# A change to a kernel

A Trainium2 kernel in Tile. Each change is traced through the code before it is run; then its result is given, and at the end why.

## The inputs

From the reference program:

~~~python
kernel_name = 'mk_seq_postln_d1_jaxref_r4_21fde0'
_drawn_inputs = setup_inputs
def setup_inputs(seed: int=0):
    np.random.seed(seed)
    _w = jnp.asarray
    def _L0_attn_setup():
        import jax, jax.numpy as jnp
        import numpy as np
        D_MODEL = 512
        NUM_HEADS = 16
        HEAD_DIM = D_MODEL // NUM_HEADS
        def _rotary(x, head_dim):
            T = x.shape[-2]
            pos = jnp.arange(T, dtype=jnp.float32)[:, None]
            dim = jnp.arange(head_dim // 2, dtype=jnp.float32)[None, :]
            angle = pos * (1.0 / jnp.power(10000.0, 2.0 * dim / head_dim))
            cos = jnp.cos(angle)
            sin = jnp.sin(angle)
            x1 = x[..., :head_dim // 2]
            x2 = x[..., head_dim // 2:]
            return jnp.concatenate([x1 * cos - x2 * sin, x2 * cos + x1 * sin], axis=-1)
        key = jax.random.key(seed)
        ks = jax.random.split(key, 9)
        B, T, D, H, HD = (2, 512, D_MODEL, NUM_HEADS, HEAD_DIM)
        s = 1.0 / np.sqrt(D)
        return {'x': jax.random.normal(ks[0], (B, T, D), jnp.float32), 'Wq': jax.random.normal(ks[1], (D, D), jnp.float32) * s, 'bq': jnp.zeros((D,), jnp.float32), 'Wk': jax.random.normal(ks[2], (D, HD), jnp.float32) * s, 'bk': jnp.zeros((HD,), jnp.float32), 'Wv': jax.random.normal(ks[3], (D, HD), jnp.float32) * s, 'bv': jnp.zeros((HD,), jnp.float32), 'Wo': jax.random.normal(ks[4], (D, D), jnp.float32) * s, 'bo': jnp.zeros((D,), jnp.float32)}
    _L0_attn_in = _L0_attn_setup()
    def _L0_ffn_setup():
        import jax, jax.numpy as jnp
        import numpy as np
        EPS = 1e-08
        def _quantize(w):
            gamma = jnp.mean(jnp.abs(w))
            return jnp.clip(jnp.round(w / (gamma + EPS)), -1.0, 1.0)
        def _bitlinear(x, w):
            return jnp.matmul(x, _quantize(w).T)
        key = jax.random.key(seed)
        k1, k2, k3, k4 = jax.random.split(key, 4)
        d, h = (512, 1408)
        x = jax.random.normal(k1, (4, 512, d), dtype=jnp.float32)
        w1 = jax.random.normal(k2, (h, d), dtype=jnp.float32)
        w2 = jax.random.normal(k3, (h, d), dtype=jnp.float32)
        w3 = jax.random.normal(k4, (d, h), dtype=jnp.float32)
        return {'x': x, 'w1': w1, 'w2': w2, 'w3': w3}
    _L0_ffn_in = _L0_ffn_setup()
    _d = {'L0_attn_x': _L0_attn_in['x'], 'L0_attn_Wq': _L0_attn_in['Wq'], 'L0_attn_bq': _L0_attn_in['bq'], 'L0_attn_Wk': _L0_attn_in['Wk'], 'L0_attn_bk': _L0_attn_in['bk'], 'L0_attn_Wv': _L0_attn_in['Wv'], 'L0_attn_bv': _L0_attn_in['bv'], 'L0_attn_Wo': _L0_attn_in['Wo'], 'L0_attn_bo': _L0_attn_in['bo'], 'L0_ffn_w1': _L0_ffn_in['w1'], 'L0_ffn_w2': _L0_ffn_in['w2'], 'L0_ffn_w3': _L0_ffn_in['w3']}
    _x0 = _d['L0_attn_x']
    _d['L0_attn_x'] = jax.random.normal(jax.random.fold_in(jax.random.key(seed), 1), (4, 512, 512), dtype=_x0.dtype)
    del _x0
    return _d
def setup_inputs(seed=0):
    import zlib
    import numpy as np
    out = dict(_drawn_inputs(seed))
    spreads = {'L0_attn_bq': (0.0, 0.553),
     'L0_attn_bk': (0.0, 0.764),
     'L0_attn_bv': (0.0, 0.1),
     'L0_attn_bo': (0.0, 0.1)}
    factors = {}
    for name, (base, spread) in spreads.items():
        noise = np.random.default_rng([zlib.crc32(name.encode()), seed]).standard_normal(out[name].shape)
        drawn = base * np.exp(spread * noise) if base else spread * noise
        out[name] = jnp.asarray(drawn.astype(out[name].dtype))
    for name, factor in factors.items():
        out[name] = (out[name] * factor).astype(out[name].dtype)
    return out
~~~

## The kernel

This version passes the check below.

~~~python
from contextlib import ExitStack
import concourse.bass as bass
import concourse.tile as tile
from concourse import mybir
from concourse.bass import ts
from concourse.masks import make_identity
from concourse._compat import with_exitstack
F32 = mybir.dt.float32
F32R = mybir.dt.float32r
BF16 = mybir.dt.bfloat16
AF = mybir.ActivationFunctionType
ALU = mybir.AluOpType
AX = mybir.AxisListType
PSUM = bass.MemoryType.PSUM
DRAM = bass.MemoryType.DRAM
P = 128
HD = 32
HALF = HD // 2
LN_EPS = 1e-5
Q_EPS = 1e-8
@with_exitstack
def postln_block(
    ctx: ExitStack,
    tc: tile.TileContext,
    x: bass.AP,
    xT: bass.AP,
    wq: bass.AP,
    bq: bass.AP,
    wkv: bass.AP,
    bkv: bass.AP,
    wo: bass.AP,
    bo: bass.AP,
    wf: bass.AP,
    cos: bass.AP,
    sin: bass.AP,
    out: bass.AP,
):
    nc = tc.nc
    B, T, D = x.shape
    NC = D // P
    NT = T // P
    NF = wf.shape[1]
    NG = P // HD
    SCALE = 1.0 / float(HD) ** 0.5
    W = 512
    const = ctx.enter_context(tc.tile_pool(name="const", bufs=1))
    small = ctx.enter_context(tc.tile_pool(name="small", bufs=2))
    work = ctx.enter_context(tc.tile_pool(name="work", bufs=2))
    xp = ctx.enter_context(tc.tile_pool(name="xp", bufs=8))
    hp = ctx.enter_context(tc.tile_pool(name="hp", bufs=8))
    wp = ctx.enter_context(tc.tile_pool(name="wp", bufs=4))
    esp = ctx.enter_context(tc.tile_pool(name="esp", bufs=6))
    dram = ctx.enter_context(tc.tile_pool(name="dram", bufs=1, space=DRAM))
    ps_sc = ctx.enter_context(tc.tile_pool(name="ps_sc", bufs=2, space=PSUM))
    ps_acc = ctx.enter_context(tc.tile_pool(name="ps_acc", bufs=1, space=PSUM))
    ps_mm = ctx.enter_context(tc.tile_pool(name="ps_mm", bufs=2, space=PSUM))
    pin = tc.keep_in_program_order
    def mm(out, lhsT, rhs, start, stop):
        tc.keep_in_program_order(nc.tensor.matmul(out, lhsT=lhsT, rhs=rhs, start=start, stop=stop))
    def move(out, in_):
        pin(nc.sync.dma_start(out=out, in_=in_))
    def transpose(out, in_, identity):
        tc.keep_in_program_order(nc.tensor.transpose(out, in_, identity))
    ident = const.tile([P, P], F32, name="ident")
    make_identity(nc, ident)
    ones = const.tile([P, P], F32, name="ones")
    nc.gpsimd.memset(ones, 1.0)
    ones_r = const.tile([P, P], F32R, name="ones_r")
    nc.gpsimd.memset(ones_r.bitcast(F32), 1.0)
    eps_t = const.tile([P, 1], F32, name="eps_t")
    nc.gpsimd.memset(eps_t, LN_EPS)
    wkv_sb = const.tile([P, NC, P], F32, name="wkv_sb")
    wq_sb = const.tile([P, NC, D], F32, name="wq_sb")
    wo_sb = const.tile([P, NC, D], F32, name="wo_sb")
    bq_sb = const.tile([P, NC], F32, name="bq_sb")
    bkv_sb = const.tile([P, 1], F32, name="bkv_sb")
    bo_sb = const.tile([P, D], F32, name="bo_sb")
    cos_sb = const.tile([P, T], F32, name="cos_sb")
    sin_sb = const.tile([P, T], F32, name="sin_sb")
    class Batch:
        pass
    batches = [Batch() for _ in range(B)]
    def load_xT(b):
        batches[b].xT = work.tile([P, NC, T], F32, tag="xT", name="xT", bufs=1)
        for c in range(NC):
            move(batches[b].xT[:, c, :], xT[b, :, c, :])
    move(wkv_sb, wkv.rearrange("(c p) m -> p c m", p=P))
    load_xT(0)
    move(bkv_sb, bkv)
    move(bq_sb, bq)
    move(cos_sb, cos)
    move(sin_sb, sin)
    for c in range(NC):
        move(wq_sb[:, c, :], wq[ts(c, P), :])
    kept = [[dram.tile([P, W], F32R, name=f"w{m}_{f}") for f in range(NF)] for m in range(3)]
    def quantized():
        jobs = [(m, last, f) for m in range(3) for last in (False, True) for f in range(NF)]
        raws, part, hi = {}, {}, {}
        def load(k):
            if k < len(jobs):
                m, _, f = jobs[k]
                raws[k] = wp.tile([P, W], F32, tag="wd", name="raw", bufs=5)
                nc.gpsimd.dma_start(out=raws[k], in_=wf[m, f])
        AHEAD = 3
        for k in range(AHEAD):
            load(k)
        for k, (m, last, f) in enumerate(jobs):
            load(k + AHEAD)
            raw = raws.pop(k)
            if not last:
                if f == 0:
                    part[m] = small.tile([P, NF], F32, tag="part", name="part")
                junk = small.tile([P, W], BF16, tag="sgn", name="junk")
                pin(nc.scalar.activation(junk, raw, AF.Abs, accum_out=part[m][:, f : f + 1]))
                if f == NF - 1:
                    row = small.tile([P, 1], F32, tag="row", name="row")
                    nc.vector.tensor_reduce(row, part[m], AX.X, ALU.add)
                    pg = ps_mm.tile([P, 1], F32, tag="mm", name="pg")
                    mm(pg, ones, row, True, True)
                    gamma = small.tile([P, 1], F32, tag="gamma", name="gamma")
                    nc.vector.tensor_scalar(gamma, pg, 1.0 / (NF * W * P), Q_EPS, ALU.mult, ALU.add)
                    hi[m] = small.tile([P, 1], F32, tag="hi", name="hi")
                    nc.vector.tensor_scalar(hi[m], gamma, 0.5, None, ALU.mult)
            else:
                sgn = small.tile([P, W], BF16, tag="sgn", name="sgn")
                pin(nc.scalar.activation(sgn, raw, AF.Sign, bias=hi[m]))
                q = wp.tile([P, W], F32R, tag="wg", name="q")
                pin(nc.vector.scalar_tensor_tensor(q, raw, hi[m], sgn, ALU.is_gt, ALU.min))
                nc.gpsimd.dma_start(out=kept[m][f].bitcast(F32), in_=q.bitcast(F32))
            yield
    swap = [(i + HALF) % HD for i in range(HD)]
    def rotated(outs, src, bias, r, n, pool):
        w = work.tile([P, T], F32, tag="rot_b", name="w")
        a = work.tile([P, T], F32, tag="rot_c", name="a", bufs=1)
        if pool:
            nc.gpsimd.tensor_tensor(a[0:n], r[0:n], cos_sb[0:n], ALU.mult)
        else:
            nc.vector.scalar_tensor_tensor(a[0:n], src[0:n], bias[0:n], cos_sb[0:n], ALU.add, ALU.mult)
        nc.vector.stream_shuffle(w[0:n], r[0:n], swap)
        nc.vector.tensor_tensor(w[0:n], w[0:n], sin_sb[0:n], ALU.mult)
        for out, rows in outs:
            nc.vector.tensor_tensor(out, a[rows], w[rows], ALU.add)
    def project_in(b):
        s = batches[b]
        n = P - HD
        pk = ps_mm.tile([P, T], F32, tag="mm", name="pk")
        for c in range(NC):
            mm(pk, wkv_sb[:, c, :], s.xT[:, c, :], c == 0, c == NC - 1)
            if c == 1:
                yield -1.8
        kv = work.tile([P, T], F32, tag="rot_a", name="kv")
        nc.scalar.activation(kv, pk, AF.Identity, bias=bkv_sb)
        s.kT = work.tile([P, T], F32, tag="kT", name="kT", bufs=3)
        rotated(
            [(s.kT[0:n], slice(0, n)), (s.kT[n:P], slice(0, HD))], pk, bkv_sb, kv, n, b == 0
        )
        yield 1.8
        s.qT = []
        for c in range(NC):
            while 2 * NC + 2 <= b * NC + c and now - NT * (b * NC + c - 2 * NC - 2) < NT:
                yield 0
            pq = ps_mm.tile([P, T], F32, tag="mm", name="pq")
            for d in range(NC):
                mm(pq, wq_sb[:, d, ts(c, P)], s.xT[:, d, :], d == 0, d == NC - 1)
                if d == 1:
                    yield -1.8
            r = work.tile([P, T], F32, tag="rot_a", name="r")
            nc.scalar.activation(r, pq, AF.Identity, bias=bq_sb[:, c : c + 1])
            s.qT.append(work.tile([P, T], F32, tag="qT", name="qT", bufs=10))
            rotated(
                [(s.qT[c], slice(0, P))], pq, bq_sb[:, c : c + 1], r, P, b == 0
            )
            if c == 0:
                pv = ps_mm.tile([P, NT, HD], F32, tag="mm", name="pv")
                for t in range(NT):
                    transpose(pv[:, t, :], kv[n:P, ts(t, P)], ident[n:P, n:P])
                s.v = work.tile([P, NT, HD], F32, tag="v", name="v", bufs=3)
                nc.scalar.copy(s.v, pv)
            yield 1.8
        if b + 1 < B:
            load_xT(b + 1)
    def maxima(b, c, t):
        s = batches[b]
        if t == 0:
            s.mx[c] = small.tile([P, NG, NT], F32, tag="mx", name="mx")
        for j in range(2):
            ps = ps_sc.tile([P, 2, T], F32, tag="sc", name="ps")
            for i in range(2):
                rows = ts(2 * j + i, HD)
                mm(ps[:, i, :], s.qT[c][rows, ts(t, P)], s.kT[rows, :], True, True)
            with tc.high_priority():
                nc.vector.tensor_reduce(s.mx[c][:, 2 * j : 2 * j + 2, t], ps, AX.X, ALU.max)
    def spread(b, c):
        s = batches[b]
        pm = ps_mm.tile([NG * NT, P], F32, tag="mm", name="pm")
        transpose(pm, s.mx[c].rearrange("p i t -> p (i t)"), ident)
        m = small.tile([NG * NT, 2, P], F32R, tag="m", name="m")
        mH, mL = m[:, 0, :], m[:, 1, :]
        nc.scalar.mul(mH, pm, -1.0)
        nc.vector.scalar_tensor_tensor(mL, pm, -1.0, mH.bitcast(F32), ALU.mult, ALU.subtract)
        s.negm[c] = work.tile([P, T], F32R, tag="negm", name="negm", bufs=3)
        yield
        rows = dram.tile([2, NG, T], F32, tag="rows", name="rows", bufs=3)
        move(rows.rearrange("n i (t k) -> (i t) n k", k=P), m.bitcast(F32))
        yield
        for n in range(2):
            move(s.negm[c].bitcast(F32).rearrange("(i r) k -> i r k", r=HD)[:, n], rows[n])
        yield
    def scores(b, c, t):
        s = batches[b]
        pss = []
        for j in range(2):
            ps = ps_sc.tile([P, 2, T], F32, tag="sc", name="ps")
            pss.append(ps)
            for i in range(2):
                rows = ts(2 * j + i, HD)
                mm(ps[:, i, :], s.kT[rows, ts(t, P)], s.qT[c][rows, :], True, False)
        for j, ps in enumerate(pss):
            for i in range(2):
                rows = slice(HD * (2 * j + i), HD * (2 * j + i) + 2)
                mm(ps[:, i, :], ones_r[rows, :], s.negm[c][rows, :], False, True)
        es = []
        for j, ps in enumerate(pss):
            e = esp.tile([P, 2, T], F32, tag="es", name="es")
            with tc.high_priority():
                nc.scalar.activation(e, ps, AF.Exp, scale=SCALE)
            es.append(e)
        if b > 0:
            if t == 0:
                s.first = es
            elif t == 1:
                s.total = [work.tile([P, 2, T], F32, tag=f"total{j}", name="total", bufs=1) for j in range(2)]
                for j in range(2):
                    nc.gpsimd.tensor_tensor(s.total[j], s.first[j], es[j], ALU.add)
            else:
                for j in range(2):
                    nc.gpsimd.tensor_tensor(s.total[j], s.total[j], es[j], ALU.add)
        return es
    def columns(out, left, right, start, stop):
        for i in range(NG):
            mm(out[ts(i, HD), :], left, right[i // 2][:, i % 2, :], start, stop)
    def weigh(b, c, t, es):
        s = batches[b]
        if t == 0:
            s.acc = ps_acc.tile([P, T], F32, tag="acc", name="acc")
            s.ctxT[c] = work.tile([P, T], F32, tag="ctxT", name="ctxT", bufs=6)
        columns(s.acc, s.v[:, t, :], es, t == 0, t == NT - 1)
        if b == 0:
            if t == 0:
                s.den = ps_acc.tile([P, T], F32, tag="den", name="den")
            columns(s.den, ones[:, 0:HD], es, t == 0, t == NT - 1)
        if t == NT - 1:
            nc.scalar.copy(s.ctxT[c], s.acc)
    def normalize(b, c):
        s = batches[b]
        if b > 0:
            s.den = ps_acc.tile([P, T], F32, tag="den", name="den")
            columns(s.den, ones[:, 0:HD], s.total, True, True)
        sums = work.tile([P, T], F32, tag="sums", name="sums", bufs=1)
        nc.scalar.copy(sums, s.den)
        yield
        flat = [dram.tile([NG, T], F32, tag=f"flat{i}", name="flat", bufs=3) for i in range(2)]
        move(flat[0], sums.rearrange("(i r) k -> i r k", r=HD)[:, 0])
        yield
        few = small.tile([P, NG * T // P], F32, tag="few", name="few")
        move(few, flat[0].rearrange("i (r j) -> (i r) j", r=HD))
        yield
        pin(nc.vector.reciprocal(few, few))
        move(flat[1].rearrange("i (r j) -> (i r) j", r=HD), few)
        yield
        rden = work.tile([P, T], F32, tag="rden", name="rden", bufs=1)
        for i in range(NG):
            move(rden[ts(i, HD), :], flat[1][i].partition_broadcast(HD))
        yield
        pin(nc.vector.tensor_tensor(s.ctxT[c], s.ctxT[c], rden, ALU.mult))
        yield
    def layernorm(hs, mv):
        rstd = small.tile([P, NT], F32, tag="rstd", name="rstd")
        nc.scalar.activation(rstd, mv[:, :, 1], AF.Sqrt, bias=eps_t)
        nc.vector.reciprocal(rstd, rstd)
        shift = small.tile([P, NT], F32, tag="shift", name="shift")
        nc.vector.scalar_tensor_tensor(shift, mv[:, :, 0], -1.0, rstd, ALU.mult, ALU.mult)
        for t, h in enumerate(hs):
            nc.scalar.activation(
                h, h, AF.Identity, bias=shift[:, t : t + 1], scale=rstd[:, t : t + 1]
            )
    def stats(h, mv, t):
        st = small.tile([P, 6], F32, tag="st", name="st", bufs=4)
        nc.vector.bn_stats(st, h)
        nc.vector.bn_aggr(mv[:, t, :], st)
    def load_x(b):
        batches[b].x = []
        for t in range(NT):
            xt = xp.tile([P, D], F32, tag="x", name="xt")
            move(xt, x[b, ts(t, P), :])
            nc.gpsimd.tensor_tensor(xt, xt, bo_sb, ALU.add)
            batches[b].x.append(xt)
    def split(head, tail, whole):
        nc.scalar.copy(head, whole)
        nc.vector.tensor_tensor(tail, whole, head.bitcast(F32), ALU.subtract)
    def load_weight(m, f):
        tag, bufs = ("wd", 5) if m == 2 else ("wg", 4)
        w = wp.tile([P, W], F32R, tag=tag, name=tag, bufs=bufs)
        move(w.bitcast(F32), kept[m][f].bitcast(F32))
        return w
    def project_out(b):
        s = batches[b]
        mv = small.tile([P, NT, 2], F32, tag="mv", name="mv")
        for t in range(NT):
            po = ps_mm.tile([P, D], F32, tag="mm", name="po")
            for c in range(NC):
                mm(po, s.ctxT[c][:, ts(t, P)], wo_sb[:, c, :], c == 0, c == NC - 1)
                if c == 1:
                    yield -1.8
            nc.vector.tensor_tensor(s.x[t], s.x[t], po, ALU.add)
            stats(s.x[t], mv, t)
            if t == NT - 1:
                layernorm(s.x, mv)
            yield 1.8
        ready = slot + 2
        while slot < ready or (b and not batches[b - 1].y_done):
            yield 0
        s.y = [work.tile([P, NC, T], F32R, tag=f"y{i}", name=f"y{i}", bufs=1) for i in range(2)]
        s.y_done = False
        for t in range(NT):
            pt = ps_mm.tile([P, NC, P], F32, tag="mm", name="pt")
            for c in range(NC):
                transpose(pt[:, c, :], s.x[t][:, ts(c, P)], ident)
            split(s.y[0][:, :, ts(t, P)], s.y[1][:, :, ts(t, P)], pt)
            yield 0.9
        s.w = [load_weight(m, 0) for m in range(2)] + [load_weight(0, 1)]
        fill.add(feed_forward(b))
    def feed_forward(b):
        s = batches[b]
        mv = small.tile([P, NT, 2], F32, tag="mv2", name="mv2")
        after = [(m, f) for f in range(NF) for m in range(2)][3:]
        for first in range(0, NF, 4):
            fs = range(first, min(first + 4, NF))
            h, w3 = [], []
            for f in fs:
                ps = []
                for m in range(2):
                    w = s.w.pop(0).rearrange("p (c m) -> p c m", c=NC)
                    if after:
                        s.w.append(load_weight(*after.pop(0)))
                    g = ps_mm.tile([P, T], F32, tag="mm", name="gu")
                    for c in range(NC):
                        for i, part in enumerate(s.y):
                            mm(g, w[:, c, :], part[:, c, :], c == 0 and i == 0, c == NC - 1 and i == 1)
                    ps.append(g)
                    if m == 0:
                        th = work.tile([P, T], F32, tag="th", name="th")
                        nc.scalar.activation(th, g, AF.Tanh, scale=0.5)
                        yield 1.9
                w3.append(load_weight(2, f))
                hw = work.tile([P, T], F32, tag="hw", name="hw")
                nc.vector.scalar_tensor_tensor(hw, th, 1.0, ps[1], ALU.add, ALU.mult)
                parts = [hp.tile([P, T], F32R, tag="h", name=f"h{i}") for i in range(2)]
                split(*parts, hw)
                h.append(parts)
                s.y_done = f == NF - 1
                yield 1.9
            for t in range(NT):
                po = ps_mm.tile([P, D], F32, tag="mm", name="po")
                for n, w in enumerate(w3):
                    for i in range(2):
                        mm(
                            po,
                            h[n][i][:, ts(t, P)],
                            w,
                            n == 0 and i == 0,
                            n == len(w3) - 1 and i == 1,
                        )
                nc.vector.scalar_tensor_tensor(s.x[t], po, 0.5, s.x[t], ALU.mult, ALU.add)
                if fs[-1] == NF - 1:
                    stats(s.x[t], mv, t)
                    if t == NT - 1:
                        layernorm(s.x, mv)
                yield 0.24 * 2 * len(w3)
        for t in range(NT):
            move(out[b, ts(t, P), :], s.x[t])
    class Fill:
        def __init__(self):
            self.gens, self.urgent, self.due, self.turn, self.open = [], [], 0.0, True, None
        def add(self, gen):
            self.gens.append(gen)
        def next_of(self, gens):
            while gens:
                length = next(gens[0], None)
                if length is not None:
                    self.open = gens if length < 0 else None
                    return abs(length)
                gens.pop(0)
            return None
        def one(self):
            if self.open is not None:
                return self.next_of(self.open)
            kinds = (self.urgent, self.gens) if self.turn else (self.gens, self.urgent)
            for gens in kinds:
                length = self.next_of(gens)
                if length:
                    self.turn = gens is self.gens
                    return length
            return 0
        def draw(self, us):
            self.due += us
            while self.due > 0.9:
                length = self.one()
                if not length:
                    self.due = 0.0
                    break
                self.due -= length
    fill = Fill()
    weights = quantized()
    def quantize(n):
        for _ in range(n):
            next(weights, None)
    for s in batches:
        s.negm, s.mx, s.ctxT, s.qT = {}, {}, {}, []
    steps = [(b, c, t) for b in range(B) for c in range(NC) for t in range(NT)]
    LEAD = 6
    PER = NC * NT
    late = []
    slot = 0
    now = 0
    def next_slot(us):
        nonlocal slot
        slot += 1
        for entry in list(late):
            if slot >= entry[0] and next(entry[1], "end") == "end":
                late.remove(entry)
        fill.draw(us)
    def find_maxima(n):
        if n >= len(steps):
            return
        b, c, t = steps[n]
        while len(batches[b].qT) <= c:
            fill.one()
        maxima(b, c, t)
        if t == NT - 1:
            late.append((slot + 1, spread(b, c)))
    def feed(b):
        fill.urgent.append(project_out(b))
        yield
    fill.add(project_in(0))
    while not batches[0].qT:
        fill.one()
    for b in range(1, B):
        fill.add(project_in(b))
    for n in range(LEAD):
        find_maxima(n)
        quantize(2)
        next_slot(3.0)
        if n == 0:
            move(wo_sb, wo.rearrange("(c p) m -> p c m", p=P))
            move(bo_sb, bo.partition_broadcast(P))
    last = None
    for n, (b, c, t) in enumerate(steps):
        now = n
        pace = (1.8, 4.2, 4.8)[min(b, 2)]
        es = scores(b, c, t)
        if last is not None:
            weigh(*last)
        last = (b, c, t, es)
        if t == NT - 1:
            begin = slot + (4 if b else 3)
            late.append((begin, normalize(b, c)))
            if c == NC - 1:
                late.append((begin + 6, feed(b)))
                load_x(b)
        next_slot(0.4 * pace if b else 0)
        find_maxima(n + LEAD)
        quantize(4)
        next_slot(0.6 * pace if b else pace)
    weigh(*last)
    while late:
        next_slot(4.0)
    while fill.gens or fill.urgent:
        next_slot(4.0)
def kernel(
    L0_attn_x, L0_attn_Wq, L0_attn_bq, L0_attn_Wk, L0_attn_bk, L0_attn_Wv, L0_attn_bv,
    L0_attn_Wo, L0_attn_bo, L0_ffn_w1, L0_ffn_w2, L0_ffn_w3,
):
    import numpy as np
    import concourse.bacc as bacc
    from concourse.bass_utils import run_bass_kernel_spmd
    f32 = np.float32
    B, T, D = L0_attn_x.shape
    F = L0_ffn_w1.shape[0]
    NC, NF = D // P, F // P
    pos = np.arange(T, dtype=f32)[:, None]
    dim = np.arange(HALF, dtype=f32)[None, :]
    angle = pos * (f32(1.0) / np.power(f32(10000.0), f32(2.0) * dim / f32(HD)))
    c, s = np.cos(angle).T, np.sin(angle).T
    cos = np.tile(np.concatenate([c, c]), (P // HD, 1))
    sin = np.tile(np.concatenate([-s, s]), (P // HD, 1))
    def tiles(w):
        return np.asarray(w).reshape(NF, P, NC, P).transpose(0, 3, 2, 1).reshape(NF, P, D)
    wk, wv = np.asarray(L0_attn_Wk), np.asarray(L0_attn_Wv)
    bk, bv = np.asarray(L0_attn_bk), np.asarray(L0_attn_bv)
    ins = {
        "x": L0_attn_x,
        "xT": np.asarray(L0_attn_x).reshape(B, T, NC, P).transpose(0, 3, 2, 1),
        "wq": L0_attn_Wq,
        "bq": np.asarray(L0_attn_bq).reshape(-1, P).T,
        "wkv": np.concatenate([wk, wk, wk, wv], axis=1),
        "bkv": np.concatenate([bk, bk, bk, bv])[:, None],
        "wo": L0_attn_Wo,
        "bo": L0_attn_bo,
        "wf": np.stack(
            [tiles(L0_ffn_w1), tiles(L0_ffn_w2), np.asarray(L0_ffn_w3).T.reshape(NF, P, D)]
        ),
        "cos": cos,
        "sin": sin,
    }
    nc = bacc.Bacc("TRN2", target_bir_lowering=False, num_devices=1)
    arrays, args = {}, []
    for name, a in ins.items():
        a = np.ascontiguousarray(a)
        arrays[f"in_{name}"] = a
        args.append(
            nc.dram_tensor(f"in_{name}", a.shape, mybir.dt.from_np(a.dtype), kind="ExternalInput").ap()
        )
    args.append(nc.dram_tensor("out_0", L0_attn_x.shape, F32, kind="ExternalOutput").ap())
    with tile.TileContext(nc) as tc:
        postln_block(tc, *args)
    r = run_bass_kernel_spmd(nc, [arrays], core_ids=[0])
    return r.results[0]["out_0"]
~~~

## The check

Each version is built for the chip and then run in the instruction-level simulator with its race detector on. The run must end, and the outputs must be finite and agree with the reference within bounds. A version can fail by a data race, a semaphore race, a deadlock, NaN or inf, wrong values, a read of memory that it has not written, or a refusal by the build. The simulator fills memory that was never written with NaN and refuses most reads of bytes that still belong to an earlier tile. Tile gives a tile its slot at its first write; tiles of one tag take their slots in the order in which the code first writes them, while other ready work may be reordered; a deadlock over slots is found when the kernel is built.

## Change 1, to the kernel above

~~~diff
--- before.py
+++ after.py
@@ -81,9 +81,10 @@
         pass
     batches = [Batch() for _ in range(B)]
     def load_xT(b):
-        batches[b].xT = work.tile([P, NC, T], F32, tag="xT", name="xT", bufs=1)
+        batches[b].xT = []
         for c in range(NC):
-            move(batches[b].xT[:, c, :], xT[b, :, c, :])
+            batches[b].xT.append(work.tile([P, T], F32, tag="xT", name="xT", bufs=6))
+            move(batches[b].xT[c], xT[b, :, c, :])
     move(wkv_sb, wkv.rearrange("(c p) m -> p c m", p=P))
     load_xT(0)
     move(bkv_sb, bkv)
@@ -92,9 +93,11 @@
     move(sin_sb, sin)
     for c in range(NC):
         move(wq_sb[:, c, :], wq[ts(c, P), :])
+    load_xT(1)
     kept = [[dram.tile([P, W], F32R, name=f"w{m}_{f}") for f in range(NF)] for m in range(3)]
     def quantized():
-        jobs = [(m, last, f) for m in range(3) for last in (False, True) for f in range(NF)]
+        order = ((0, False), (1, False), (0, True), (2, False), (1, True), (2, True))
+        jobs = [(m, last, f) for m, last in order for f in range(NF)]
         raws, part, hi = {}, {}, {}
         def load(k):
             if k < len(jobs):
@@ -109,10 +112,11 @@
             raw = raws.pop(k)
             if not last:
                 if f == 0:
-                    part[m] = small.tile([P, NF], F32, tag="part", name="part")
-                junk = small.tile([P, W], BF16, tag="sgn", name="junk")
+                    part[m] = small.tile([P, NF], F32, tag="part", name="part", bufs=3)
+                junk = work.tile([P, W], BF16, tag="th", name="junk")
                 pin(nc.scalar.activation(junk, raw, AF.Abs, accum_out=part[m][:, f : f + 1]))
-                if f == NF - 1:
+            else:
+                if f == 0:
                     row = small.tile([P, 1], F32, tag="row", name="row")
                     nc.vector.tensor_reduce(row, part[m], AX.X, ALU.add)
                     pg = ps_mm.tile([P, 1], F32, tag="mm", name="pg")
@@ -121,8 +125,7 @@
                     nc.vector.tensor_scalar(gamma, pg, 1.0 / (NF * W * P), Q_EPS, ALU.mult, ALU.add)
                     hi[m] = small.tile([P, 1], F32, tag="hi", name="hi")
                     nc.vector.tensor_scalar(hi[m], gamma, 0.5, None, ALU.mult)
-            else:
-                sgn = small.tile([P, W], BF16, tag="sgn", name="sgn")
+                sgn = work.tile([P, W], BF16, tag="th", name="sgn")
                 pin(nc.scalar.activation(sgn, raw, AF.Sign, bias=hi[m]))
                 q = wp.tile([P, W], F32R, tag="wg", name="q")
                 pin(nc.vector.scalar_tensor_tensor(q, raw, hi[m], sgn, ALU.is_gt, ALU.min))
@@ -145,7 +148,7 @@
         n = P - HD
         pk = ps_mm.tile([P, T], F32, tag="mm", name="pk")
         for c in range(NC):
-            mm(pk, wkv_sb[:, c, :], s.xT[:, c, :], c == 0, c == NC - 1)
+            mm(pk, wkv_sb[:, c, :], s.xT[c], c == 0, c == NC - 1)
             if c == 1:
                 yield -1.8
         kv = work.tile([P, T], F32, tag="rot_a", name="kv")
@@ -161,7 +164,7 @@
                 yield 0
             pq = ps_mm.tile([P, T], F32, tag="mm", name="pq")
             for d in range(NC):
-                mm(pq, wq_sb[:, d, ts(c, P)], s.xT[:, d, :], d == 0, d == NC - 1)
+                mm(pq, wq_sb[:, d, ts(c, P)], s.xT[d], d == 0, d == NC - 1)
                 if d == 1:
                     yield -1.8
             r = work.tile([P, T], F32, tag="rot_a", name="r")
@@ -177,7 +180,7 @@
                 s.v = work.tile([P, NT, HD], F32, tag="v", name="v", bufs=3)
                 nc.scalar.copy(s.v, pv)
             yield 1.8
-        if b + 1 < B:
+        if b + 1 < B and b:
             load_xT(b + 1)
     def maxima(b, c, t):
         s = batches[b]
@@ -343,6 +346,8 @@
                     w = s.w.pop(0).rearrange("p (c m) -> p c m", c=NC)
                     if after:
                         s.w.append(load_weight(*after.pop(0)))
+                    if len(w3) < len(fs):
+                        w3.append(load_weight(2, fs[len(w3)]))
                     g = ps_mm.tile([P, T], F32, tag="mm", name="gu")
                     for c in range(NC):
                         for i, part in enumerate(s.y):
@@ -352,7 +357,6 @@
                         th = work.tile([P, T], F32, tag="th", name="th")
                         nc.scalar.activation(th, g, AF.Tanh, scale=0.5)
                         yield 1.9
-                w3.append(load_weight(2, f))
                 hw = work.tile([P, T], F32, tag="hw", name="hw")
                 nc.vector.scalar_tensor_tensor(hw, th, 1.0, ps[1], ALU.add, ALU.mult)
                 parts = [hp.tile([P, T], F32R, tag="h", name=f"h{i}") for i in range(2)]
@@ -377,8 +381,11 @@
                     if t == NT - 1:
                         layernorm(s.x, mv)
                 yield 0.24 * 2 * len(w3)
+        late.append((slot + 2, store(b)))
+    def store(b):
         for t in range(NT):
-            move(out[b, ts(t, P), :], s.x[t])
+            move(out[b, ts(t, P), :], batches[b].x[t])
+        yield
     class Fill:
         def __init__(self):
             self.gens, self.urgent, self.due, self.turn, self.open = [], [], 0.0, True, None
@@ -438,7 +445,7 @@
             fill.one()
         maxima(b, c, t)
         if t == NT - 1:
-            late.append((slot + 1, spread(b, c)))
+            late.append((slot + 2, spread(b, c)))
     def feed(b):
         fill.urgent.append(project_out(b))
         yield
@@ -475,7 +482,7 @@
     weigh(*last)
     while late:
         next_slot(4.0)
-    while fill.gens or fill.urgent:
+    while fill.gens or fill.urgent or late:
         next_slot(4.0)
 def kernel(
     L0_attn_x, L0_attn_Wq, L0_attn_bq, L0_attn_Wk, L0_attn_bk, L0_attn_Wv, L0_attn_bv,
~~~

### Trace

1. The diff, hunk by hunk.
 - `load_xT`: the one [P,NC,T] tile with `bufs=1` becomes four [P,T] tiles of tag "xT" with `bufs=6`.
 - `load_xT(1)` is now issued after the wq loads.
 - Quantizer: new job order, "part" gets 3 bufs, junk/sgn move from `small` tag "sgn" to `work` tag "th", and the gamma/hi block moves to f==0 of the `last` phase.
 - `project_in` uses `s.xT[c]`, and its closing load is guarded by `and b`.
 - w3 loads (tag "wd") move ahead of the gate and up matmuls.
 - Output stores move to `store(b)`, queued in `late`.
 - `spread` is queued at `slot + 2` instead of `slot + 1`.
 - The final loop also waits on `late`.

2. Space. In bytes per partition, small tiles padded to 32:
 - const: 3*512 + 3*32 + 2048 + 2*8192 + 3*2048 = 26208.
 - work: xT 12288, rot_b 4096, rot_c 2048, rot_a 4096, kT 6144, qT 20480, v 1536, negm 6144, totals 8192, ctxT 12288, sums and rden 4096, y 16384, th 4096, hw 4096, in all 105984.
 - xp 16384, hp 16384, wp 10240+8192, esp 24576.
 - small: part 192, row/gamma/hi 192, mx 128, m 2048, few 128, mv/mv2/rstd/shift 256, st 128, in all 3072.
 - The total is 211040. The Trainium skill's SBUF page gives 224 KiB less 16 KiB, which is 212992. It fits with about 1,800 bytes left.

3. Can `load_xT(1)` block the sync queue for ever? Batch 0 takes slots 0-3 and batch 1 takes 4 and 5; its tiles 2 and 3 need batch 0's tiles 0 and 1 released. `move` is pinned, so every later sync DMA stands behind them. The releasing reader is `mm(pq, wq_sb[:, d, ts(c, P)], s.xT[d], ...)` at c=3. Its inputs wq, bq, cos and sin are moved before `load_xT(1)`. The lead draws 3.0 per slot and the remaining three c's cost 3.6 each, so the c=3 matmuls are issued by the fourth lead slot, ahead of any `scores` on the PE. Nothing before them on the PE needs a later sync DMA. No cycle here.

4. Later xT loads. `project_in(0)` loads nothing at its end, `project_in(1)` loads batch 2, and `project_in(2)` loads batch 3. Each batch's list exists before its reads, and each set of old readers is already issued by then. The operand shapes are [P,128] and [P,512], as before.

5. Quantizer. NF=11, so jobs 0-10 are (0,F), 11-21 (1,F), 22-32 (0,T), 33-43 (2,F), 44-54 (1,T), 55-65 (2,T). part[0] has all its columns by k=10 and is read at k=22; part[1] is full by 21 and read at 44; part[2] is full by 43 and read at 55. Three buffers hold all three. hi[2] takes hi[0]'s slot, whose last read is k=32. Raw tiles: at most k..k+3 are live against 5 slots. The count is 12 jobs in the lead plus 4 per step, so job 65 is issued at step 13. `project_out(0)` and the "th" tiles of the feed-forward come after step 15, so `kept` is written first and the shared "th" tag sees the quantizer's tiles first.

6. w3. Each group loads at most four tiles against five "wd" slots, and the previous group's `po` matmuls are issued before the next group's first load. Every `w3[n]` exists when it is used: group 8..10 has three entries after two f's. This closes.

7. Is `negm` filled before `scores` reads it, now that `spread` starts a slot later? `spread` has stages split by yields. Stage 1 does the transpose, `m` and `s.negm[c] = work.tile(...)` with no write to it. Stage 2 does `move(rows...)`. Stage 3 is the only writer: `move(s.negm[c].bitcast(F32)...[:, n], rows[n])`.
 A middle group first, g=1. The lead ends with slot=6. Step 0 takes slot to 7 and 8; step 1's first `next_slot` gives 9, and `find_maxima(7)` queues 11. Slot 10 does nothing. Step 2 runs stage 1 at 11 and stage 2 at 12, and step 3 runs stage 3 at 13. `scores(0,1,0)` is at step 4, so it is in time. In general, maxima finish at step 4g-3, stage 3 is at the first slot of step 4g-1, and the scores are at 4g.

8. The first group runs in the lead, which has one `next_slot` per trip. `slot` starts at 0.
 - n=0,1,2: slot goes to 1, 2, 3.
 - n=3: `find_maxima(3)` has t == NT-1 and slot 3, so it queues (5, spread(0,0)). `next_slot` gives 4, and `slot >= entry[0]` is 4>=5, false.
 - n=4: slot 5, stage 1.
 - n=5: slot 6, stage 2, the move into `rows`.
 The lead ends because LEAD is 6. The `qT` loops call `fill.one()`, which never advances `slot` or `late`, so no other place runs stage 3.

9. The main loop's step 0 opens with `es = scores(b, c, t)` before any `next_slot`. Inside, `mm(ps[:, i, :], ones_r[rows, :], s.negm[c][rows, :], False, True)` reads rows 32i and 32i+1 of negm[0]. The key exists, so there is no Python error, but the tile has no write in program order. The two moves are traced only in the following `next_slot(0.4 * pace if b else 0)`, at slot 7. Tile therefore finds no producer for this read; the later moves come after it as writes following a read. With the old `slot + 1`, stage 3 ran at slot 6, the last lead trip.

10. Could the matmul still get the right data through reordering? No dependency makes the read wait for a write traced after it, and the PE matmul is pinned in program order. negm[0] is also the first tile of its tag, so no earlier tile supplies data. The NaN that would follow comes after the unwritten read itself.

11. Stores. `late.append((slot + 2, store(b)))` is drained by `while fill.gens or fill.urgent or late`, so the last batch's output is issued. The delay is two slots against a whole batch before x is reused.

12. Weighing. The xT ring, quantizer order, w3 ring and space all close. The fault in steps 8-9 is certain on every schedule: the first score step reads negm[0] before any write to it exists. The forecast is a read of memory never written, with a build-side complaint about the same read as the smaller alternative.

Verdict before the run: it reads memory that it has not written, or goes out of bounds (chance of passing: 3 in 100).

### Result

The version read memory that it had not written, or went out of bounds.

~~~text
RuntimeError: Attempt to read data for sbuf tensor negm_341 (id: 74) accessed memory that's uninitialized
~~~

## Trying a fix

Steps 8 and 9 of the trace found this fault. The message's sbuf tensor `negm_341` (id 74) is the tile behind `s.negm[0]` of batch 0: with `slot + 2` its only writing moves fall at slot 7, after `scores(0,0,0)` has read it. A repair can bring stage 3 back to slot 6; later groups can keep the delay.

~~~diff
--- before.py
+++ after.py
@@ -446,5 +446,5 @@
         maxima(b, c, t)
         if t == NT - 1:
-            late.append((slot + 2, spread(b, c)))
+            late.append((slot + (1 if n < LEAD else 2), spread(b, c)))
     def feed(b):
         fill.urgent.append(project_out(b))
~~~

For n=3 the entry is queued at slot 4, so the three stages run at slots 4, 5 and 6 and both negm moves precede `scores(0,0,0)`. Later groups have stage 3 one step before their scores. No tile or byte is added. The first negm moves stand behind `load_xT(1)` on the sync queue, but the c=3 reads it waits for are issued in the lead. A race hidden by the early stop remains the main risk, and a small one. Chance of passing: 88 in 100.

The patched version passed the check.

The pass confirms that queuing the first group's `spread` one slot earlier cures the fault, with no further fault shown in the simulator; the patched version was not run on a chip. Both writing moves are now traced before the first `scores`, and no extra order is added. The patch gives up the delay for one of the sixteen groups and keeps the rest of the change.

## Why change 1 failed

The deciding rule is that a read is ordered only behind writes traced before it; a write traced later waits for that read instead. It rests on the code and the message. Before the change, `slot + 1` put the first group's last stage in the last trip of the lead.

A chip would be harmed too (not run). Key tile t=0 of the first group would be shifted by whatever SBUF held, while t=1 to t=3 use the true maxima. The shift then does not cancel in the softmax, so wrong values are expected.

The trace in hindsight. Steps 8 and 9 decided it. Step 7 holds as well: a later group has its writes traced in step 4g-1, before its scores at step 4g, so the fault is confined to the first group. Recounted and in agreement: 211040 bytes against about 208 KiB, job 65 at step 13, and the c=3 projection by the fourth lead slot.

The failing run confirms the unwritten read. The patched version's pass settles the xT ring, the quantizer order, the w3 loads, the delayed stores and the later groups' `slot + 2` for the simulator, because it keeps them all. The "whole batch" of margin in step 11 is false. `feed_forward(0)` is added to `fill.gens` only at the end of `project_out(0)`, which comes after step 24. Its yields sum to about 63, drawn at 4.2 a step up to step 31 and 4.8 after that, so `store(0)` cannot be queued before step 38. `load_x(2)`, which reuses the slots of batch 0's x, comes at step 47, so the margin is under ten steps of a sixteen-step batch. The pass shows that the two slots of delay still fit. No step rested on left-out lines.

To carry over. When a start slot of a staged generator is delayed, recount the first group through the prologue, where each trip may advance the slot once rather than twice, and check that its last stage, the one that writes, is traced before the first reader.
